# A change to a kernel

A Trainium2 kernel in raw Bass. Each change is traced through the code before it is run; then its result is given, and at the end why.

## The inputs

From the reference program:

~~~python
kernel_name = 'mk_adj_ffn_d1_adj_256_5d840a'
~~~

The reference program's inputs, by name, type and shape:

~~~text
x: float32 [4096, 256]
adj: int32 [4096, 4096]
L0_gnn_W: float32 [4, 256, 64]
L0_gnn_a: float32 [4, 128, 1]
L0_ffn_ln1_w: float32 [256]
L0_ffn_ln2_w: float32 [256]
L0_ffn_wq: float32 [256, 256]
L0_ffn_wk: float32 [128, 256]
L0_ffn_wv: float32 [128, 256]
L0_ffn_wo: float32 [256, 256]
L0_ffn_router_w: float32 [8, 256]
L0_ffn_w1: float32 [8, 682, 256]
L0_ffn_w2: float32 [8, 256, 682]
L0_ffn_w3: float32 [8, 682, 256]
~~~

## The kernel

This version passes the check below. Parts that the changes do not touch are left out, as marked.

~~~python
from contextlib import ExitStack
import numpy as np
import concourse.bass as bass
from concourse import mybir
P = 128
N = 4096
C = 256
KC = C // P
NT = N // P
CH = 512
NC = N // CH
TPC = CH // P
H = 4
D = C // H
DA = D + 1
PARTS = 3
GW = PARTS * DA
KV = 2
VW = 2 * (D + 1)
QKW = 6 * P
E = 8
HID = 682
MF = HID // P
# ... lines 24 to 37 stand in the diff
ACT = mybir.ActivationFunctionType
AX = mybir.AxisListType
F32 = mybir.dt.float32
BF16 = mybir.dt.bfloat16
U32 = mybir.dt.uint32
F32R = mybir.dt.float32r
class Pool:
    def __init__(self, nc, ctx):
        self.nc, self.ctx, self.sems = nc, ctx, []
    def sb(self, name, shape, dt=F32):
        return self.ctx.enter_context(self.nc.sbuf_tensor(name, shape, dt))
    def bank(self, name, dt=F32, banks=1):
        cols = banks * (512 if dt == F32 else 1024)
        return self.ctx.enter_context(self.nc.psum_tensor(name, [P, cols], dt))
    def sem(self, name):
        if not self.sems:
            self.ctx.callback(self.clear)
        self.sems.append(self.nc.alloc_semaphore(name=name))
        return self.sems[-1]
# ... lines 57 to 59 left out
class Chain:
    def __init__(self, eng, sem):
        self.eng, self.sem, self.n = eng, sem, 0
    def step(self, ins):
        self.n += 1
        ins.then_inc(self.sem, 1)
        self.eng.wait_ge(self.sem, self.n)
def spread(ap, axis, count):
    ap = ap.unsqueeze(axis)
    shape = list(ap.shape)
    shape[axis] = count
    return ap.to_broadcast(shape)
def inverse_root(chain, v, root, y, t, roots_out, n):
    chain.eng.wait_ge(roots_out, n)
# ... lines 74 to 78 left out
def graph_prepare(nc, io, keep):
    with ExitStack() as ctx:
# ... lines 81 to 85 left out
        ident = m.sb("gp_ident", [P, P])
# ... lines 87 to 95 left out
        wh = m.sb("gp_wh", [P, NT, H, DA])
        rows = m.sb("gp_rows", [H, N])
# ... lines 98 to 139 left out
        stored = m.sem("gp_stored")
        block = ctx.enter_context(nc.Block())
        LOADS = 5
        def run(eng, pair):
            with eng.Fori(0, NT // 2 - 1) as i:
                pair(i, False)
            pair(NT // 2 - 1, True)
# ... lines 147 to 159 left out
        def _(pe):
            pe.wait_ge(loaded, 16 * LOADS)
            for k in range(KC):
                for h in range(H):
                    for s in range(2):
                        col = k * 2 * H + (1 - s) * H + h
# ... lines 166 to 169 left out
            def turn(b, done, kept):
                pe.wait_ge(xn_done, done)
                if kept is not None:
                    pe.wait_ge(xt_kept, kept)
                for k in range(KC):
                    last = pe.transpose(ps_t[b][:, k * P:(k + 1) * P], xn[:, b, k * P:(k + 1) * P], ident[:])
                last.then_inc(xn_turned, 1)
            def pair(i, last_pair):
# ... lines 178 to 199 left out
        def _(act):
# ... lines 201 to 204 left out
            def pair(i, last):
# ... lines 206 to 252 left out
        def _(dve):
# ... lines 254 to 267 left out
            def pair(i, last):
# ... lines 269 to 299 left out
def layer_norm_tail(chain, st, mu, var, tmp, var_done, raw_var=None):
# ... lines 301 to 314 left out
    STEPS = H * NP2
# ... lines 316 to 336 left out
        rows_in = [m.sem(f"ga_rows_in{h}") for h in range(H)]
        x_in = m.sem("ga_x_in")
        turned = m.sem("ga_turned")
# ... lines 340 to 346 left out
        stored = m.sem("ga_stored")
# ... lines 348 to 385 left out
                def turn(n):
                    q, k, b = n // (NP2 // 4), n % (NP2 // 4), n % AHEAD
                    if k == 0:
                        pe.wait_ge(adj_in[q], c * 16 + 16)
                    if n >= AHEAD:
                        pe.wait_ge(no_edge_kept[n % 2], c * (NP2 // 2) + (n - AHEAD) // 2 + 1)
                    for j in range(2):
                        for it in range(TPC):
                            last = pe.transpose(ps_t[b][:, j * CH + it * P:j * CH + (it + 1) * P],
                                                nat[:, q, it, (2 * k + j) * P:(2 * k + j + 1) * P], identb[:])
                    last.then_inc(turned, 1)
# ... lines 397 to 514 left out
def products(pe, out, lhs, rhs, start=True, stop=True, shared=False):
    n = len(lhs)
    for k in range(n):
        (lh, ll), (rh, rl) = lhs[k], rhs[k]
        pe.matmul(out, lh, rh, start=start and k == 0, stop=False, skip_group_check=shared)
        pe.matmul(out, lh, rl, start=False, stop=False, skip_group_check=shared)
        last = pe.matmul(out, ll, rh, start=False, stop=stop and k == n - 1, skip_group_check=shared)
    return last
def project_qkv(nc, io, keep):
    with ExitStack() as ctx:
# ... lines 525 to 527 left out
        raw = m.sb("pq_raw", [P, KC, QKW + P])
        wh = m.sb("pq_wh", [P, KC, QKW + P], F32R)
        wl = m.sb("pq_wl", [P, KC, QKW + P], F32R)
        ln1 = m.sb("pq_ln1", [P, KC])
        ident = m.sb("pq_ident", [P, P])
# ... lines 533 to 564 left out
        turned = m.sem("pq_turned")
# ... lines 566 to 578 left out
        stored = m.sem("pq_stored")
# ... lines 580 to 582 left out
        def run(eng, chunk):
            with eng.Fori(0, NC // 2 - 1) as pair:
                for b in range(2):
                    chunk(pair * 2 + b, b, pair, False)
            for b in range(2):
                chunk(NC - 2 + b, b, NC // 2 - 1, b == 1)
        @block.sync
        def _(sp):
            def load_trig(c, b):
                sp.dma_start(trig[b][:], io["trig"][:, :, bass.ds(c * CH, CH)]).then_inc(trig_in[b], 16)
            def chunk(c, b, pair, last):
# ... lines 594 to 597 left out
                at = bass.ds(c * CH, CH)
# ... lines 599 to 627 left out
        def _(act):
            def high_part(c, b):
                act.wait_ge(turned, c + 1)
                for k in range(KC):
                    act.activation(hh[b][:, k, :], ps_t[k][:], ACT.Copy, scale=ln1[:, k:k + 1]).then_inc(hh_done, 1)
# ... lines 633 to 652 left out
        def _(pe):
            def turn(c):
                pe.wait_ge(hn_done, c * TPC + TPC)
                for k in range(KC):
                    for it in range(TPC):
                        last = pe.transpose(ps_t[k][:, it * P:(it + 1) * P], hn[:, it, k * P:(k + 1) * P], ident[:])
                last.then_inc(turned, 1)
            def chunk(c, b, pair, last_chunk):
# ... lines 661 to 663 left out
                for j in range(3):
# ... lines 665 to 668 left out
                    for s, ps in ((0, ps_a), (1, ps_b)):
                        col = slice((2 * j + s) * P, (2 * j + s + 1) * P)
# ... lines 671 to 674 left out
                for it in range(TPC):
                    tok = slice(it * P, (it + 1) * P)
# ... lines 677 to 685 left out
        def _(dve):
# ... lines 687 to 691 left out
            def low_part(c, b):
                for k in range(KC):
                    dve.wait_ge(hh_done, c * KC + (k + 1))
                    dve.scalar_tensor_tensor(hl[b][:, k, :], ps_t[k][:], ln1[:, k:k + 1], hh[b][:, k, :].bitcast(F32), ALU.mult,
                                             ALU.subtract).then_inc(hl_done, 1)
            def chunk(c, b, pair, last):
                if not last:
                    dve.wait_ge(turned, c + 1)
                    normalise(c + 1)
                dve.wait_ge(trig_in[b], pair * 16 + 16)
                dve.wait_ge(moved[b], pair * (16 * MOVES))
                for j in range(3):
# ... lines 704 to 711 left out
                    dve.tensor_tensor(ta[:, j, :], ta[:, j, :], tb[:, j, :], ALU.add).then_inc(rope_done, 1)
                    dve.wait_ge(rope_done, c * 3 + (j + 1))
                    dve.wait_ge(rh_done, c * 3 + (j + 1))
                    dve.tensor_tensor(rl[b][:, j, :], ta[:, j, :], rh[b][:, j, :].bitcast(F32), ALU.subtract).then_inc(rl_done, 1)
                dve.wait_ge(vh_done, c + 1)
                vt = va[:, bass.ds(c * TPC, TPC), :, :].rearrange("p t g d -> p (t g) d")
                dve.tensor_tensor(vt[:, :, DA:DA + D], ps_v[:].rearrange("p (t g d) -> p (t g) d", g=KV, d=D),
                                  vt[:, :, 0:D].bitcast(F32), ALU.subtract).then_inc(vl_done, 1)
            dve.wait_ge(loaded, 16 * LOADS)
            dve.wait_ge(wh_done, 1)
            dve.tensor_tensor(wl[:], raw[:], wh[:].bitcast(F32), ALU.subtract).then_inc(wl_done, 1)
# ... lines 723 to 731 left out
            dve.tensor_scalar(mean_square[:], mean_square[:], 1e-6, None, ALU.add).then_inc(ms_done, 1)
            with dve.Fori(0, NT // 4) as i:
                for b in range(4):
                    t = i * 4 + b
                    dve.tensor_scalar(y[:, bass.ds(t, 1), :], y[:, bass.ds(t, 1), :], mu[:, bass.ds(t, 1)], rstd[:, bass.ds(t, 1)],
                                      ALU.subtract, ALU.mult).then_inc(y_done, 1)
# ... lines 738 to 740 left out
            low_part(0, 0)
            run(dve, chunk)
def sequence_attention(nc, io, keep):
    with ExitStack() as ctx:
        m = Pool(nc, ctx)
        identb = m.sb("sa_identb", [P, P], BF16)
        ident = m.sb("sa_ident", [P, P])
        late_k = m.sb("sa_late_k", [P, P], BF16)
# ... lines 749 to 755 stand in the diff
        qa = [m.sb(f"sa_qa{b}", [P, CH], F32R) for b in range(3)]
        qb = [m.sb(f"sa_qb{b}", [DA, CH], F32R) for b in range(3)]
        mx = [m.sb(f"sa_mx{b}", [P, TPC, NC]) for b in range(2)]
        m4 = [m.sb(f"sa_m4{b}", [P, TPC]) for b in range(2)]
        dg = m.sb("sa_dg", [P, TPC, P], F32R)
        ph = [m.sb(f"sa_ph{b}", [P, CH], F32R) for b in range(3)]
        pl = [m.sb(f"sa_pl{b}", [P, CH], F32R) for b in range(3)]
# ... lines 763 to 765 left out
        ps_n = [m.bank(f"sa_ps_n{b}") for b in range(2)]
# ... lines 767 to 769 left out
        ps_x = m.bank("sa_ps_x")
# ... lines 771 to 786 left out
        ph_done = m.sem("sa_ph_done")
        pl_done = m.sem("sa_pl_done")
# ... lines 789 to 793 left out
        stored = [m.sem(f"sa_stored{b}") for b in range(2)]
        block = ctx.enter_context(nc.Block())
        ROUNDS = [(c, b) for c in range(NC) for b in range(2)]
        R = len(ROUNDS)
        first = [[(it, kc, CH if kc < c else (it + 1) * P) for it in range(TPC) for kc in range(c + 1)] for c, _ in ROUNDS]
        second = [[(kt, max(0, kt - c * TPC) * P) for kt in range((c + 1) * TPC)] for c, _ in ROUNDS]
        first_before = [sum(map(len, first[:n])) for n in range(R + 1)]
        second_before = [sum(map(len, second[:n])) for n in range(R + 1)]
        FIRST, SECOND = first_before[R], second_before[R]
        assert FIRST % 2 == 0
        EARLY, MARGIN, BOOST = 5, 1, 2
        def ahead(n, i):
            within, all_ = spread_at(n) - MARGIN + 1 if len(second[n]) > 4 else 1, len(first[n + 1])
            def until(i):
                return 0 if i == 0 else min(all_, BOOST + i * (all_ - BOOST) // within)
# ... lines 809 to 816 stand in the diff
            sp.wait_ge(zeros_set, 1)
            with sp.Fori(0, KV) as g:
                for n, (c, b) in enumerate(ROUNDS):
                    sp.wait_ge(y_done, g * R + (n + 1))
# ... lines 821 to 827 stand in the diff
            sp.wait_ge(blanked, 16 * KV * len(BLANKED_AT))
        @block.gpsimd
        def _(pool):
            pool.memset(onesf[:], 1.0).then_inc(ones_set, 1)
            for tile, name in ((identb, "ident"), (late_k, "late_k"), (late_q, "late_q")):
                pool.dma_start(tile[:], io[name]).then_inc(cast_in, 16)
            with pool.Fori(0, KV) as g:
                rows = bass.ds(g * D, D)
                pool.wait_ge(p_used, g * SECOND)
                def load_kv(tiles, done):
                    at = slice(tiles.start * P, tiles.stop * P)
                    pool.dma_start(ks[0:D, at], io["k_high"][rows, at]).then_inc(done, 16)
                    pool.dma_start(ks[D:P, at], io["k_low"][rows, at]).then_inc(done, 16)
                    pool.dma_start(kb[0:D, at], io["k_high"][rows, at]).then_inc(done, 16)
                    pool.dma_start(va[:, tiles], io["va"][bass.ds(g, 1), :, tiles, :].rearrange("g p t d -> (g p) t d")).then_inc(done, 16)
                load_kv(slice(0, TPC), kv_first_in)
                for n, (c, b) in enumerate(ROUNDS):
                    if n >= 3:
                        pool.wait_ge(p_used, g * SECOND + second_before[n - 2])
                    head, at = bass.ds(g * (2 * D) + b * D, D), slice(c * CH, (c + 1) * CH)
                    pool.dma_start(qa[n % 3][0:D, :], io["q_high"][head, at]).then_inc(q_in[n % 3], 16)
                    pool.dma_start(qa[n % 3][D:P, :], io["q_high"][head, at]).then_inc(q_in[n % 3], 16)
                    pool.dma_start(qb[n % 3][0:D, :], io["q_low"][head, at]).then_inc(q_in[n % 3], 16)
# ... lines 851 to 853 left out
        def _(pe):
# ... lines 855 to 857 left out
            with pe.Fori(0, KV) as g:
                def first_pass(n, some):
# ... lines 860 to 863 left out
                    for i in some:
                        it, kc, cols = first[n][i]
                        step = first_before[n] + i
                        pe.wait_ge(part_max[step % 2], g * (FIRST // 2) + step // 2)
                        ps = ps_n[step % 2]
# ... lines 869 to 879 left out
                def scores(n, i):
                    c, _ = ROUNDS[n]
                    kt, lo = second[n][i]
                    step = second_before[n] + i
                    pe.wait_ge(pl_done, g * SECOND + max(0, step - 2))
                    ps, keys = ps_s[step % 3], slice(kt * P, (kt + 1) * P)
# ... lines 886 to 890 left out
                def weigh(n, i):
                    kt, lo = second[n][i]
# ... lines 893 to 933 left out
        def _(act):
# ... lines 935 to 940 left out
            with act.Fori(0, KV) as g:
# ... lines 942 to 949 left out
                def exps(n, i):
                    lo, step = second[n][i][1], second_before[n] + i
                    act.wait_ge(full_scored, g * SECOND + (step + 1))
                    act.activation(ps_s[step % 3][:, lo:CH], ps_s[step % 3][:, lo:CH], ACT.Exp, scale=D ** -0.5).then_inc(exp_done, 1)
                def high_part(n, i):
                    lo, step = second[n][i][1], second_before[n] + i
                    act.wait_ge(exp_done, g * SECOND + (step + 1))
                    act.wait_ge(p_used, g * SECOND + max(0, step - 2))
                    act.activation(ph[step % 3][:, lo:CH], ps_s[step % 3][:, lo:CH], ACT.Copy).then_inc(ph_done, 1)
# ... lines 959 to 969 left out
        def _(dve):
            dve.memset(zeros[:], 0.0).then_inc(zeros_set, 1)
            dve.wait_ge(const_in, 16)
            with dve.Fori(0, KV) as g:
                def maxima(n, some):
                    for i in some:
                        it, kc, cols = first[n][i]
# ... lines 977 to 988 left out
                def finish(n):
# ... lines 990 to 994 left out
                    dve.tensor_tensor(yo[n % 2][:], px[:, :, 0:D], spread(rec[:], 2, D), ALU.mult).then_inc(y_done, 1)
                maxima(0, range(len(first[0])))
                shift(0)
                for n in range(R):
                    for i, (kt, lo) in enumerate(second[n]):
                        step = second_before[n] + i
                        dve.wait_ge(ph_done, g * SECOND + (step + 1))
                        dve.tensor_tensor(pl[step % 3][:, lo:CH], ps_s[step % 3][:, lo:CH], ph[step % 3][:, lo:CH].bitcast(F32),
                                          ALU.subtract).then_inc(pl_done, 1)
# ... lines 1004 to 1010 left out
def join_and_route(nc, io, keep):
    with ExitStack() as ctx:
        m = Pool(nc, ctx)
        y = keep.y
        ident = m.sb("jr_ident", [P, P])
# ... lines 1016 to 1021 left out
        ln2 = m.sb("jr_ln2", [P, KC])
        plan = m.sb("jr_plan", [P, PLAN_COLS])
        before = m.sb("jr_before", [P, P], BF16)
# ... lines 1025 to 1039 left out
        first = m.sb("jr_first", [P, NT, E])
        second = m.sb("jr_second", [P, NT, E])
        pick = m.sb("jr_pick", [P, NT, E])
        chosen = m.sb("jr_chosen", [P, NT, E], BF16)
        top = m.sb("jr_top", [P, NT])
        within = m.sb("jr_within", [P, NT, E])
# ... lines 1046 to 1052 stand in the diff
        ended = m.sb("jr_ended", [P, SLOTS, E])
        owner = m.sb("jr_owner", [P, SLOTS])
        ps_t = [[m.bank(f"jr_ps_t{b}{k}") for k in range(KC)] for b in range(2)]
        ps_y = [m.bank(f"jr_ps_y{b}") for b in range(2)]
        ps_l = m.bank("jr_ps_l")
        ps_g = m.bank("jr_ps_g")
# ... lines 1059 to 1066 left out
        expert_in = [m.sem(f"jr_expert_in{b}") for b in range(2)]
# ... lines 1068 to 1096 left out
        def _(sp):
            sp.dma_start(wo[:], io["w_o"].rearrange("(k p) o -> p k o", p=P)).then_inc(loaded, 16)
            sp.dma_start(ident[:], io["ident"]).then_inc(loaded, 16)
            sp.dma_start(wr[:], io["w_r"].rearrange("(k p) o -> p k o", p=P)).then_inc(loaded, 16)
            sp.dma_start(ln2[:], io["ln2"]).then_inc(loaded, 16)
            sp.dma_start(plan[:], io["plan"]).then_inc(loaded, 16)
# ... lines 1103 to 1134 left out
        def _(pe):
# ... lines 1136 to 1138 left out
            with pe.Fori(0, NC // 2) as i:
# ... lines 1140 to 1146 left out
                for b in range(2):
                    pe.wait_ge(ah_done, i * 2 + (b + 1))
                    pe.wait_ge(al_done, i * 2 + (b + 1))
                    for half in range(2):
                        pe.wait_ge(y2_done, i * 4 + max(0, 2 * b + half - 1))
                        for j in range(2):
                            tok = slice((2 * half + j) * P, (2 * half + j + 1) * P)
# ... lines 1154 to 1231 left out
        def _(dve):
# ... lines 1233 to 1236 left out
            with dve.Fori(0, NC // 2) as i:
# ... lines 1238 to 1242 left out
                for q in range(4):
                    dve.wait_ge(joined, i * 4 + (q + 1))
                    yt = y[:, bass.ds(i * 8 + 2 * q, 2), :]
                    dve.tensor_tensor(yt, yt, ps_y[q % 2][:].rearrange("p (t f) -> p t f", t=2), ALU.add).then_inc(y2_done, 1)
            dve.wait_ge(sq_done, NT // 2)
            dve.tensor_scalar(var[:], sq[:], 1.0 / C, 1e-6, ALU.mult, ALU.add).then_inc(ms_done, 1)
            inverse_root(chain, var[:], root[:], r2[:], tmp[:], root_done, 1)
            def normalise(c):
                tiles = slice(c * TPC, (c + 1) * TPC)
                dve.tensor_tensor(hn[:, tiles, :], y[:, tiles, :], spread(r2[:, tiles], 2, C), ALU.mult).then_inc(hn_done, 1)
            def keep_scores(c):
                dve.wait_ge(lt_turned, c + 1)
                dve.tensor_copy(lg[:, c * TPC:(c + 1) * TPC, :], ps_g[:, 0:TPC * E].rearrange("p (t e) -> p t e", e=E)).then_inc(lg_kept, 1)
# ... lines 1256 to 1270 left out
            dve.tensor_tensor(lg[:], lg[:], spread(one[:], 2, E), ALU.subtract).then_inc(shifted, 1)
# ... lines 1272 to 1283 left out
            chain.step(dve.scalar_tensor_tensor(w8[:], first[:], -2.0, w8[:], ALU.mult, ALU.add))
            choose(second)
            chain.step(dve.tensor_tensor(pick[:], second[:], first[:], ALU.add))
# ... lines 1287 to 1289 left out
            chain.step(dve.tensor_copy(of_tile[:].rearrange("p t e -> p (t e)"), ps_g[:, 0:NT * E]))
            old = of_tile
            for n in range(NT.bit_length() - 1):
                new, far = upto[n % 2], 1 << n
                chain.step(dve.tensor_copy(new[:, 0:far, :], old[:, 0:far, :]))
# ... lines 1295 to 1301 stand in the diff
            chain.step(dve.tensor_tensor(ended[:], spread(end[:], 1, SLOTS), spread(plan[:, SLOT], 2, E), ALU.is_le))
            chain.step(dve.tensor_reduce(owner[:], ended[:], AX.X, ALU.add))
# ... lines 1304 to 1310 stand in the diff
                chain.step(dve.tensor_tensor(pick[:], old[:], mine[:], ALU.mult))
                chain.step(dve.tensor_reduce(place[:], pick[:], AX.X, ALU.add))
                dve.tensor_copy(keep.place[:, r, :], place[:]).then_inc(places_done, 1)
                dve.wait_ge(places_done, r + 1)
            chain.step(dve.tensor_reduce(one[:], w8[:], AX.X, ALU.add))
            chain.step(dve.tensor_scalar(one[:], one[:], 1e-9, None, ALU.add))
            chain.step(dve.reciprocal(one[:], one[:]))
            for r, mine in enumerate((first, second)):
                chain.step(dve.tensor_tensor(pick[:], lg[:], mine[:], ALU.mult))
                chain.step(dve.tensor_reduce(top[:], pick[:], AX.X, ALU.add))
                chain.step(dve.tensor_tensor(keep.share[:, r, :], top[:], one[:], ALU.mult))
            dve.wait_ge(expert_high, 1)
            dve.tensor_tensor(keep.wl[0][:], keep.raw[0][:], keep.wh[0][:].bitcast(F32), ALU.subtract).then_inc(expert_low, 1)
def gather_expert(pool, io, keep, slot):
# ... lines 1325 to 1349 stand in the diff
        xl_done = m.sem("ex_xl_done")
        expert_in = [m.sem(f"ex_expert_in{b}") for b in range(2)]
        high_split = m.sem("ex_high_split")
        low_split = m.sem("ex_low_split")
        up_done = m.sem("ex_up_done")
        silu_done = m.sem("ex_silu_done")
# ... lines 1356 to 1523 stand in the diff
        m = Pool(nc, ctx)
        y = keep.y
        got = [[m.sb(f"cb_got{b}{r}", [P, C]) for r in range(2)] for b in range(RING)]
        row_in = [[m.sem(f"cb_row_in{b}{r}") for r in range(2)] for b in range(RING)]
        half = m.sem("cb_half")
        added = m.sem("cb_added")
        stored = m.sem("cb_stored")
        block = ctx.enter_context(nc.Block())
        @block.gpsimd
        def _(pool):
            for t in range(NT):
                if t >= RING:
                    pool.wait_ge(added, t - RING + 1)
                for r in range(2):
                    pool.indirect_dma_start(got[t % RING][r][:], None, io["expert_rows"],
                                            bass.IndirectOffsetOnAxis(keep.place[:, r, t:t + 1], 0)).then_inc(row_in[t % RING][r], 16)
        @block.vector
        def _(dve):
            for t in range(NT):
                for r, done in enumerate((half, added)):
                    dve.wait_ge(row_in[t % RING][r], 16 * (t // RING + 1))
                    if r == 1:
                        dve.wait_ge(half, t + 1)
                    dve.scalar_tensor_tensor(y[:, t, :], got[t % RING][r][:], keep.share[:, r, t:t + 1], y[:, t, :],
                                             ALU.mult, ALU.add).then_inc(done, 1)
        @block.sync
        def _(sp):
            for c in range(NC):
                sp.wait_ge(added, (c + 1) * TPC)
                to = io["out"][c * CH:(c + 1) * CH, :].rearrange("(t p) f -> p t f", p=P)
                sp.dma_start(to, y[:, c * TPC:(c + 1) * TPC, :]).then_inc(stored, 16)
            sp.wait_ge(stored, 16 * NC)
class Keep:
    pass
# ... lines 1558 to 1564 stand in the diff
    scratch(nc, io)
    keep = Keep()
    with ExitStack() as ctx:
        g = Pool(nc, ctx)
        keep.s1 = g.sb("s1", [P, NT, H])
        keep.s2 = g.sb("s2", [P, NT, H])
        keep.e1 = g.sb("e1", [P, NT, H])
        keep.f1 = g.sb("f1", [P, NT, H])
        keep.mean = g.sb("mean_wh", [P, C])
        keep.ge = g.sb("ge", [P, NT * H, GW], BF16)
        keep.gf = g.sb("gf", [P, NT * H, GW], BF16)
        graph_prepare(nc, io, keep)
        graph_attention(nc, io, keep)
    keep = Keep()
    with ExitStack() as ctx:
        g = Pool(nc, ctx)
        keep.y = g.sb("y", [P, NT, C])
        project_qkv(nc, io, keep)
        sequence_attention(nc, io, keep)
        keep.place = g.sb("place", [P, 2, NT], U32)
        keep.share = g.sb("share", [P, 2, NT])
        keep.owner_row = g.sb("owner_row", [P, SLOTS], U32)
        keep.raw = [g.sb(f"expert_raw{b}", [P, EW]) for b in range(2)]
        keep.wh = [g.sb("expert_high0", [P, EW], F32R)]
        keep.wl = [g.sb("expert_low0", [P, EW], F32R)]
# ... lines 1590 to 1594 left out
def lay_out(inputs):
    def given(name):
        return np.asarray(inputs[name])
    def turned(w):
# ... lines 1599 to 1606 left out
    up = np.zeros((E, C, UPW), w1.dtype)
    for t in range(MF):
        rows = slice(t * P, (t + 1) * P)
# ... lines 1610 to 1613 left out
    down = np.zeros((E, MT * P, C), w2.dtype)
    down[:, :HID] = w2.transpose(0, 2, 1)
    w_experts = np.zeros((E, P, EW), w1.dtype)
    for k in range(KC):
        w_experts[:, :, k * UPW:(k + 1) * UPW] = up[:, k * P:(k + 1) * P]
    w_experts[:, :, KC * UPW:KC * UPW + MT * C] = down.reshape(E, MT, P, C).transpose(0, 2, 1, 3).reshape(E, P, MT * C)
    inv_freq = 1.0 / 10000.0 ** (np.arange(0, D, 2, dtype=np.float32) / D)
    freqs = np.outer(np.arange(N, dtype=np.float32), inv_freq)
    emb = np.concatenate([freqs, freqs], axis=-1)
    cos, sin = np.cos(emb).T, np.sin(emb).T
    sin = np.concatenate([-sin[:D // 2], sin[D // 2:]])
    trig = np.stack([np.tile(cos, (P // D, 1)), np.tile(sin, (P // D, 1))], axis=1).astype(np.float32)
# ... lines 1626 to 1632 stand in the diff
    arrays = {
        "x": given("x"),
        "adj": given("adj"),
        "w_cat": w.transpose(1, 0, 2).reshape(C, C),
        "w_t": w.transpose(0, 2, 1),
        "a_t": a.reshape(H, 2, D).transpose(2, 0, 1).reshape(D, 2 * H),
        "w_qkv": np.concatenate(pieces, axis=1),
        "ln1": given("L0_ffn_ln1_w").reshape(KC, P).T,
        "ln2": given("L0_ffn_ln2_w").reshape(KC, P).T,
# ... lines 1642 to 1658 left out
    io = {name: nc.dram_tensor(name, a.shape, mybir.dt.from_np(a.dtype), kind="ExternalInput").ap() for name, a in arrays.items()}
# ... lines 1660 to 1662 left out
~~~

## The check

Each version is built for the chip and then run in the instruction-level simulator with its race detector on. The run must end, and the outputs must be finite and agree with the reference within bounds. A version can fail by a data race, a semaphore race, a deadlock, NaN or inf, wrong values, a read of memory that it has not written, or a refusal by the build. The simulator fills memory that was never written with NaN and refuses most reads of bytes that still belong to an earlier tile. The race detector takes semaphore waits and drains, with what follows from them, as order. Queue order serves between TensorE's matmuls and transposes, except in the row-tile case below; on another engine it does not order a compute instruction's write after an earlier compute instruction's read, whatever the distance. It also counts as data races, when nothing orders them, two engines on one PSUM bank and 32-partition quadrant, reads included; two matmuls from different row tiles of one tiling mode into one bank and quadrant; and two Pool instructions in which different Q7 cores both read or both write the same 16 partitions, the cores being counted from each operand's start partition. A wait on an engine's compute instruction covers its earlier compute instructions. Most reads of SBUF or PSUM bytes last written under another tensor's name are refused, padding included.

## Change 1, to the kernel above

~~~diff
--- before.py
+++ after.py
@@ -24,14 +24,15 @@
 MR = HID - MF * P
 UPW = MF * 2 * P + 64 + MR
 MT = MF + 1
-PIECES = MT - 1
-EW = (KC * UPW + MT * C + PIECES - 1) // PIECES * PIECES
-SLOTS = 2 * N // CH + E - 1
+EW = KC * UPW + MT * C
+TOK = 256
+NS = N // TOK
+SLOTS = 2 * N // TOK + E - 1
 RANK = slice(0, E)
-EDGES = slice(E, E + NC)
-UPTO = slice(E + NC, E + NC + E * E)
-SLOT = slice(E + NC + E * E, E + NC + E * E + SLOTS)
-ROW = slice(E + NC + E * E + SLOTS, E + NC + E * E + SLOTS + 1)
+EDGES = slice(E, E + NS)
+UPTO = slice(E + NS, E + NS + E * E)
+SLOT = slice(E + NS + E * E, E + NS + E * E + SLOTS)
+ROW = slice(E + NS + E * E + SLOTS, E + NS + E * E + SLOTS + 1)
 PLAN_COLS = ROW.stop
 SLOPE = 0.2
 ALU = mybir.AluOpType
@@ -749,7 +750,7 @@
         late_q = m.sb("sa_late_q", [P, P], BF16)
         onesf = m.sb("sa_onesf", [P, P])
         ones = m.sb("sa_ones", [P, DA], F32R)
-        zeros = m.sb("sa_zeros", [P, SLOTS * CH * C // (P * 4)])
+        zeros = m.sb("sa_zeros", [P, SLOTS * TOK * C // (P * 6)])
         ks = m.sb("sa_ks", [P, N], F32R)
         kb = m.sb("sa_kb", [DA, N], F32R)
         va = m.sb("sa_va", [P, NT, VW], F32R)
@@ -809,8 +810,8 @@
             return range(until(i), until(i + 1))
         def spread_at(n):
             return len(second[n]) - (EARLY if len(second[n]) > 4 else 3)
-        BLANKED_AT = (7, 11)
-        BLANK = SLOTS * CH // KV // len(BLANKED_AT)
+        BLANKED_AT = (7, 9, 11)
+        BLANK = SLOTS * TOK // KV // len(BLANKED_AT)
         @block.sync
         def _(sp):
             sp.dma_start(ident[:], io["ident"]).then_inc(const_in, 16)
@@ -821,7 +822,7 @@
                     sp.dma_start(io["ya"][c * CH:(c + 1) * CH, bass.ds(g * (2 * D) + b * D, D)].rearrange("(t p) d -> p t d", p=P),
                                  yo[n % 2][:]).then_inc(stored[n % 2], 16)
                     if n in BLANKED_AT:
-                        at = g * (SLOTS * CH // KV) + BLANKED_AT.index(n) * BLANK
+                        at = g * (SLOTS * TOK // KV) + BLANKED_AT.index(n) * BLANK
                         sp.dma_start(io["sorted_rows"][bass.ds(at, BLANK), :].rearrange("(p r) f -> p (r f)", p=P), zeros[:]).then_inc(blanked, 16)
             for b in range(2):
                 sp.wait_ge(stored[b], 8 * KV * R)
@@ -1046,7 +1047,7 @@
         of_tile = m.sb("jr_of_tile", [P, NT, E])
         upto = [m.sb(f"jr_upto{b}", [P, NT, E]) for b in range(2)]
         place = m.sb("jr_place", [P, NT])
-        over = m.sb("jr_over", [P, E, NC])
+        over = m.sb("jr_over", [P, E, NS])
         slots = m.sb("jr_slots", [P, E])
         sums = m.sb("jr_sums", [P, E, E])
         end = m.sb("jr_end", [P, E])
@@ -1295,7 +1296,7 @@
                 chain.step(dve.tensor_tensor(new[:, far:, :], old[:, far:, :], old[:, 0:NT - far, :], ALU.add))
                 old = new
             count = old[:, NT - 1, :]
-            chain.step(dve.tensor_tensor(over[:], spread(count, 2, NC), spread(plan[:, EDGES], 1, E), ALU.is_gt))
+            chain.step(dve.tensor_tensor(over[:], spread(count, 2, NS), spread(plan[:, EDGES], 1, E), ALU.is_gt))
             chain.step(dve.tensor_reduce(slots[:], over[:], AX.X, ALU.add))
             chain.step(dve.tensor_tensor(sums[:], spread(slots[:], 1, E), plan[:, UPTO].rearrange("p (a b) -> p a b", b=E), ALU.mult))
             chain.step(dve.tensor_reduce(end[:], sums[:], AX.X, ALU.add))
@@ -1304,7 +1305,7 @@
             chain.step(dve.tensor_scalar(owner[:], owner[:], E - 1.0, float(P), ALU.min, ALU.mult))
             dve.tensor_tensor(keep.owner_row[:], owner[:], plan[:, ROW].to_broadcast([P, SLOTS]), ALU.add).then_inc(owners_done, 1)
             chain.step(dve.tensor_tensor(end[:], end[:], slots[:], ALU.subtract))
-            chain.step(dve.scalar_tensor_tensor(old[:], spread(end[:], 1, NT), float(CH), old[:], ALU.mult, ALU.add))
+            chain.step(dve.scalar_tensor_tensor(old[:], spread(end[:], 1, NT), float(TOK), old[:], ALU.mult, ALU.add))
             chain.step(dve.tensor_tensor(old[:], old[:], of_tile[:], ALU.subtract))
             chain.step(dve.tensor_tensor(old[:].rearrange("p t e -> p (t e)"), old[:].rearrange("p t e -> p (t e)"), ps_l[:, 0:NT * E], ALU.add))
             for r, mine in enumerate((first, second)):
@@ -1325,25 +1326,28 @@
     return pool.indirect_dma_start(keep.raw[slot % 2][:], None, io["w_experts"],
                                    bass.IndirectOffsetOnAxis(keep.owner_row[:, slot:slot + 1], 0))
 def experts(nc, io, keep):
-    PIECE = EW // PIECES
-    TURN_AT = MT - 3
+    TT = TOK // P
+    UNITS = MT // 2
+    STEPS = SLOTS * UNITS
+    PER_SLOT = 2 * UNITS
     with ExitStack() as ctx:
         m = Pool(nc, ctx)
         ident = m.sb("ex_ident", [P, P])
         ln2 = m.sb("ex_ln2", [P, KC])
-        rows = [m.sb(f"ex_rows{b}", [P, TPC, C]) for b in range(2)]
-        xh = [m.sb(f"ex_xh{b}", [P, KC, CH], F32R) for b in range(2)]
-        xl = [m.sb(f"ex_xl{b}", [P, KC, CH], F32R) for b in range(2)]
-        silu = [m.sb(f"ex_silu{b}", [P, CH]) for b in range(2)]
-        prod = [m.sb(f"ex_prod{b}", [P, CH]) for b in range(2)]
-        ph = [m.sb(f"ex_ph{b}", [P, CH], F32R) for b in range(3)]
-        pl = [m.sb(f"ex_pl{b}", [P, CH], F32R) for b in range(3)]
-        out = [m.sb(f"ex_out{b}", [P, TPC, C]) for b in range(2)]
+        rows = [m.sb(f"ex_rows{b}", [P, TT, C]) for b in range(2)]
+        xh = [m.sb(f"ex_xh{b}", [P, KC, TOK], F32R) for b in range(2)]
+        xl = [m.sb(f"ex_xl{b}", [P, KC, TOK], F32R) for b in range(2)]
+        silu = [m.sb(f"ex_silu{b}", [P, 2, TOK]) for b in range(2)]
+        prod = [m.sb(f"ex_prod{b}", [P, 2, TOK]) for b in range(2)]
+        ph = [m.sb(f"ex_ph{b}", [P, 2, TOK], F32R) for b in range(3)]
+        pl = [m.sb(f"ex_pl{b}", [P, 2, TOK], F32R) for b in range(3)]
+        out = [m.sb(f"ex_out{b}", [P, TT, C]) for b in range(2)]
         ps_g = [m.bank(f"ex_ps_g{b}") for b in range(2)]
         ps_u = [m.bank(f"ex_ps_u{b}") for b in range(2)]
-        ps_o = [m.bank(f"ex_ps_o{b}") for b in range(TPC // 2)]
+        ps_o = m.bank("ex_ps_o")
         ps_x = [m.bank(f"ex_ps_x{k}") for k in range(KC)]
         loaded = m.sem("ex_loaded")
+        blank = m.sem("ex_blank")
         rows_in = [m.sem(f"ex_rows_in{b}") for b in range(2)]
         turned = m.sem("ex_turned")
         xh_done = m.sem("ex_xh_done")
@@ -1356,168 +1360,195 @@
         prod_done = m.sem("ex_prod_done")
         ph_done = m.sem("ex_ph_done")
         pl_done = m.sem("ex_pl_done")
-        used = m.sem("ex_used")
-        out_act = m.sem("ex_out_act")
-        out_dve = m.sem("ex_out_dve")
+        down_done = m.sem("ex_down_done")
+        out_done = m.sem("ex_out_done")
         stored = [m.sem(f"ex_stored{b}") for b in range(2)]
         block = ctx.enter_context(nc.Block())
-        assert MT % 2 == 0 and MT % 3 == 0
-        assert SLOTS % 2 == 1
+        assert MT % 2 == 0
+        def cols(mt):
+            return P if mt < MF else 64 + MR
         def tall(mt):
             return P if mt < MF else MR
-        def run(eng, slot):
-            with eng.Fori(0, SLOTS // 2) as pair:
-                for b in range(2):
-                    slot(pair * 2 + b, b, pair, False)
-            slot(SLOTS - 1, 0, SLOTS // 2, True)
+        def up_weights(w, j):
+            first, last = 2 * j, 2 * j + 1
+            lo, hi = first * 2 * P, last * 2 * P + (2 * P if last < MF else 64 + MR)
+            return w[:, 0:KC * UPW].rearrange("p (k c) -> p k c", k=KC)[:, :, lo:hi]
+        def down_weights(w, j):
+            return w[:, KC * UPW + 2 * j * C:KC * UPW + (2 * j + 2) * C]
+        def two(tile):
+            return tile[:].rearrange("p (t f) -> p t f", t=2)
         @block.sync
         def _(sp):
-            def load(s, b):
-                sp.dma_start(rows[b][:], io["sorted_rows"][bass.ds(s * CH, CH), :].rearrange("(t p) f -> p t f", p=P)).then_inc(rows_in[b], 16)
-            def slot(s, b, pair, last):
-                if not last:
-                    sp.wait_ge(turned, s * KC)
-                    load(s + 1, 1 - b)
-                sp.wait_ge(out_act, s + 1)
-                sp.wait_ge(out_dve, s + 1)
-                sp.dma_start(io["expert_rows"][bass.ds(s * CH, CH), :].rearrange("(t p) f -> p t f", p=P), out[b][:]).then_inc(stored[b], 16)
+            def load(s):
+                sp.dma_start(rows[s % 2][:], io["sorted_rows"][s * TOK:(s + 1) * TOK, :].rearrange("(t p) f -> p t f", p=P)).then_inc(rows_in[s % 2], 16)
             sp.dma_start(ident[:], io["ident"]).then_inc(loaded, 16)
             sp.dma_start(ln2[:], io["ln2"]).then_inc(loaded, 16)
-            load(0, 0)
-            run(sp, slot)
-            sp.wait_ge(stored[0], 16 * (SLOTS // 2 + 1))
+            load(0)
+            load(1)
+            for s in range(SLOTS):
+                if s + 2 < SLOTS:
+                    sp.wait_ge(turned, s + 1)
+                    load(s + 2)
+                sp.wait_ge(out_done, s + 1)
+                sp.dma_start(io["expert_rows"][s * TOK:(s + 1) * TOK, :].rearrange("(t p) f -> p t f", p=P), out[s % 2][:]).then_inc(stored[s % 2], 16)
+            sp.wait_ge(stored[0], 16 * ((SLOTS + 1) // 2))
             sp.wait_ge(stored[1], 16 * (SLOTS // 2))
         @block.gpsimd
         def _(pool):
+            for b in range(2):
+                pool.memset(prod[b][:], 0.0).then_inc(blank, 1)
             for s in range(2, SLOTS):
-                pool.wait_ge(low_split, (s - 2) * PIECES)
+                if s > 2:
+                    pool.wait_ge(low_split, (s - 2) * PER_SLOT)
                 if s >= 4:
                     pool.wait_ge(expert_in[s % 2], 16 * (s // 2 - 1))
                 gather_expert(pool, io, keep, s).then_inc(expert_in[s % 2], 16)
         @block.tensor
         def _(pe):
-            def turn(s, b, pair, k):
-                if k == 0:
-                    pe.wait_ge(rows_in[b], pair * 16 + 16)
-                for it in range(TPC):
-                    last = pe.transpose(ps_x[k][:, it * P:(it + 1) * P], rows[b][:, it, k * P:(k + 1) * P], ident[:])
+            def turn(s):
+                pe.wait_ge(rows_in[s % 2], 16 * (s // 2 + 1))
+                if s > 0:
+                    pe.wait_ge(xl_done, s)
+                for k in range(KC):
+                    for it in range(TT):
+                        last = pe.transpose(ps_x[k][:, it * P:(it + 1) * P], rows[s % 2][:, it, k * P:(k + 1) * P], ident[:])
                 last.then_inc(turned, 1)
-            def up(b, mt):
-                if mt < MF:
-                    parts = ((ps_g[mt % 2][:], mt * 2 * P, P), (ps_u[mt % 2][:], (mt * 2 + 1) * P, P))
-                else:
-                    parts = ((ps_g[mt % 2][0:64 + MR, :], mt * 2 * P, 64 + MR),)
-                for ps, at, cols in parts:
-                    last = products(pe, ps, [(keep.wh[b][:, k * UPW + at:k * UPW + at + cols],
-                                              keep.wl[b][:, k * UPW + at:k * UPW + at + cols]) for k in range(KC)],
-                                    [(xh[b][:, k, :], xl[b][:, k, :]) for k in range(KC)])
+            def up(u):
+                s, j = u // UNITS, u % UNITS
+                b = s % 2
+                if j == 0:
+                    pe.wait_ge(xl_done, s + 1)
+                if s > 0:
+                    pe.wait_ge(low_split, (s - 1) * PER_SLOT + 2 * j + 1)
+                if u >= 2:
+                    pe.wait_ge(prod_done, u - 1)
+                for half in range(2):
+                    mt = 2 * j + half
+                    at = slice(half * TOK, (half + 1) * TOK)
+                    parts = ((ps_g, mt * 2 * P), (ps_u, (mt * 2 + 1) * P)) if mt < MF else ((ps_g, mt * 2 * P),)
+                    for ps, col in parts:
+                        n = cols(mt)
+                        last = products(pe, ps[u % 2][0:n, at], [(keep.wh[b][:, k * UPW + col:k * UPW + col + n],
+                                                                  keep.wl[b][:, k * UPW + col:k * UPW + col + n]) for k in range(KC)],
+                                        [(xh[b][:, k, :], xl[b][:, k, :]) for k in range(KC)])
                 last.then_inc(up_done, 1)
-            def down(b, mt):
-                n, at = tall(mt), KC * UPW + mt * C
-                for it in range(TPC):
-                    tok = slice(it * P, (it + 1) * P)
-                    last = products(pe, ps_o[it // 2][:, (it % 2) * C:(it % 2 + 1) * C], [(ph[mt % 3][0:n, tok], pl[mt % 3][0:n, tok])],
-                                    [(keep.wh[b][0:n, at:at + C], keep.wl[b][0:n, at:at + C])],
-                                    start=mt == 0 and it % 2 == 0, stop=mt == MT - 1, shared=True)
-                last.then_inc(used, 1)
-            def slot(s, b, pair, last):
-                for mt in range(MT):
-                    if mt + 1 < MT:
-                        pe.wait_ge(prod_done, s * MT + mt)
-                        up(b, mt + 1)
-                    elif not last:
-                        pe.wait_ge(low_split, s * PIECES + PIECES)
-                        pe.wait_ge(xl_done, s * KC + 2 * KC)
-                        pe.wait_ge(prod_done, s * MT + mt)
-                        up(1 - b, 0)
-                    if mt == TURN_AT and not last:
-                        for k in range(KC):
-                            turn(s + 1, 1 - b, pair + b, k)
-                    if mt == 0:
-                        pe.wait_ge(out_act, s)
-                        pe.wait_ge(out_dve, s)
-                    pe.wait_ge(pl_done, s * MT + (mt + 1))
-                    down(b, mt)
+            def down(u):
+                s, j = u // UNITS, u % UNITS
+                b = s % 2
+                pe.wait_ge(pl_done, u + 1)
+                if s > 0:
+                    pe.wait_ge(low_split, (s - 1) * PER_SLOT + 2 * j + 2)
+                    if j == 0:
+                        pe.wait_ge(out_done, s)
+                for half in range(2):
+                    mt = 2 * j + half
+                    n, at = tall(mt), KC * UPW + mt * C
+                    for it in range(TT):
+                        tok = slice(it * P, (it + 1) * P)
+                        last = products(pe, ps_o[:, it * C:(it + 1) * C], [(ph[u % 3][0:n, half, tok], pl[u % 3][0:n, half, tok])],
+                                        [(keep.wh[b][0:n, at:at + C], keep.wl[b][0:n, at:at + C])],
+                                        start=mt == 0 and it == 0, stop=mt == MT - 1, shared=True)
+                last.then_inc(down_done, 1)
             pe.wait_ge(loaded, 32)
-            for k in range(KC):
-                turn(0, 0, 0, k)
-            pe.wait_ge(xl_done, KC)
-            up(0, 0)
-            run(pe, slot)
+            turn(0)
+            up(0)
+            up(1)
+            for u in range(STEPS):
+                s, j = u // UNITS, u % UNITS
+                if j == 0 and s + 1 < SLOTS:
+                    turn(s + 1)
+                if u + 2 < STEPS:
+                    up(u + 2)
+                down(u)
         @block.scalar
         def _(act):
-            def hidden(base, mt):
-                act.wait_ge(up_done, base + (mt + 1))
-                if mt < MF:
-                    act.activation(silu[mt % 2][:], ps_g[mt % 2][:], ACT.Silu).then_inc(silu_done, 1)
+            def split_rows(s):
+                act.wait_ge(turned, s + 1)
+                for k in range(KC):
+                    act.activation(xh[s % 2][:, k, :], ps_x[k][:, 0:TOK], ACT.Copy, scale=ln2[:, k:k + 1]).then_inc(xh_done, 1)
+            def gate(u):
+                j = u % UNITS
+                act.wait_ge(up_done, u + 1)
+                if 2 * j + 1 < MF:
+                    act.activation(silu[u % 2][:], two(ps_g[u % 2]), ACT.Silu).then_inc(silu_done, 2)
                 else:
-                    act.activation(silu[mt % 2][64:64 + MR, :], ps_g[mt % 2][0:MR, :], ACT.Silu).then_inc(silu_done, 1)
-                act.wait_ge(prod_done, base + (mt + 1))
-                act.activation(ph[mt % 3][0:tall(mt), :], prod[mt % 2][0:tall(mt), :], ACT.Copy).then_inc(ph_done, 1)
-            def split_rows(s, b, k):
-                act.wait_ge(turned, s * KC + (k + 1))
-                act.activation(xh[b][:, k, :], ps_x[k][:], ACT.Copy, scale=ln2[:, k:k + 1]).then_inc(xh_done, 1)
-            def slot(s, b, pair, last):
-                for mt in range(MT):
-                    if mt > 0:
-                        hidden(s * MT, mt)
-                    if mt < PIECES and not last:
-                        if mt == 0:
-                            act.wait_ge(used, s * MT)
-                            act.wait_ge(expert_in[1 - b], pair * 16 + 16 * b)
-                        at = slice(mt * PIECE, (mt + 1) * PIECE)
-                        act.activation(keep.wh[1 - b][:, at], keep.raw[1 - b][:, at], ACT.Copy).then_inc(high_split, 1)
-                    if mt == TURN_AT + 1 and not last:
-                        for k in range(KC):
-                            split_rows(s + 1, 1 - b, k)
-                if not last:
-                    hidden(s * MT + MT, 0)
-                act.wait_ge(used, s * MT + MT)
-                act.wait_ge(stored[b], pair * 16)
-                act.activation(out[b][:, 0:2, :], ps_o[0][:].rearrange("p (t f) -> p t f", t=2), ACT.Copy).then_inc(out_act, 1)
+                    act.activation(silu[u % 2][:, 0, :], ps_g[u % 2][:, 0:TOK], ACT.Silu).then_inc(silu_done, 1)
+                    act.activation(silu[u % 2][64:64 + MR, 1, :], ps_g[u % 2][0:MR, TOK:2 * TOK], ACT.Silu).then_inc(silu_done, 1)
+            def high_part(u):
+                act.wait_ge(prod_done, u + 1)
+                if u >= 3:
+                    act.wait_ge(down_done, u - 2)
+                act.activation(ph[u % 3][:], prod[u % 2][:], ACT.Copy).then_inc(ph_done, 1)
+            def split_weights(s, j):
+                b = s % 2
+                if s >= 2:
+                    act.wait_ge(expert_in[b], 16 * (s // 2))
+                    act.wait_ge(up_done, (s - 2) * UNITS + j + 1)
+                    act.wait_ge(down_done, (s - 2) * UNITS + j + 1)
+                act.activation(up_weights(keep.wh[b], j), up_weights(keep.raw[b], j), ACT.Copy).then_inc(high_split, 1)
+                act.activation(down_weights(keep.wh[b], j), down_weights(keep.raw[b], j), ACT.Copy).then_inc(high_split, 1)
+            def keep_out(s):
+                act.wait_ge(down_done, (s + 1) * UNITS)
+                if s >= 2:
+                    act.wait_ge(stored[s % 2], 16 * (s // 2))
+                act.activation(out[s % 2][:], two(ps_o), ACT.Copy).then_inc(out_done, 1)
             act.wait_ge(loaded, 32)
-            for k in range(KC):
-                split_rows(0, 0, k)
-            hidden(0, 0)
-            run(act, slot)
+            act.wait_ge(blank, 2)
+            split_rows(0)
+            gate(0)
+            high_part(0)
+            for u in range(STEPS):
+                s, j = u // UNITS, u % UNITS
+                if j == 0 and s > 0:
+                    keep_out(s - 1)
+                if j == 0 and s + 1 < SLOTS:
+                    split_rows(s + 1)
+                if u + 1 < STEPS:
+                    gate(u + 1)
+                if s + 1 < SLOTS:
+                    split_weights(s + 1, j)
+                if u + 1 < STEPS:
+                    high_part(u + 1)
+            keep_out(SLOTS - 1)
         @block.vector
         def _(dve):
-            def hidden(base, mt):
-                n = tall(mt)
-                dve.wait_ge(silu_done, base + (mt + 1))
-                if mt < MF:
-                    dve.tensor_tensor(prod[mt % 2][:], silu[mt % 2][:], ps_u[mt % 2][:], ALU.mult).then_inc(prod_done, 1)
+            def split_rows(s):
+                for k in range(KC):
+                    dve.wait_ge(xh_done, s * KC + (k + 1))
+                    last = dve.scalar_tensor_tensor(xl[s % 2][:, k, :], ps_x[k][:, 0:TOK], ln2[:, k:k + 1],
+                                                    xh[s % 2][:, k, :].bitcast(F32), ALU.mult, ALU.subtract)
+                last.then_inc(xl_done, 1)
+            def gated(u):
+                j = u % UNITS
+                dve.wait_ge(silu_done, 2 * (u + 1))
+                if 2 * j + 1 < MF:
+                    dve.tensor_tensor(prod[u % 2][:], silu[u % 2][:], two(ps_u[u % 2]), ALU.mult).then_inc(prod_done, 1)
                 else:
-                    dve.tensor_tensor(prod[mt % 2][0:MR, :], silu[mt % 2][64:64 + MR, :], ps_g[mt % 2][64:64 + MR, :],
+                    dve.tensor_tensor(prod[u % 2][:, 0, :], silu[u % 2][:, 0, :], ps_u[u % 2][:, 0:TOK], ALU.mult)
+                    dve.tensor_tensor(prod[u % 2][0:MR, 1, :], silu[u % 2][64:64 + MR, 1, :], ps_g[u % 2][64:64 + MR, TOK:2 * TOK],
                                       ALU.mult).then_inc(prod_done, 1)
-                dve.wait_ge(ph_done, base + (mt + 1))
-                dve.tensor_tensor(pl[mt % 3][0:n, :], prod[mt % 2][0:n, :], ph[mt % 3][0:n, :].bitcast(F32),
-                                  ALU.subtract).then_inc(pl_done, 1)
-            def split_rows(s, b, k):
-                dve.wait_ge(xh_done, s * KC + (k + 1))
-                dve.scalar_tensor_tensor(xl[b][:, k, :], ps_x[k][:], ln2[:, k:k + 1], xh[b][:, k, :].bitcast(F32),
-                                         ALU.mult, ALU.subtract).then_inc(xl_done, 1)
-            def slot(s, b, pair, last):
-                for mt in range(MT):
-                    if mt > 0:
-                        hidden(s * MT, mt)
-                    if mt < PIECES and not last:
-                        at = slice(mt * PIECE, (mt + 1) * PIECE)
-                        dve.wait_ge(high_split, s * PIECES + (mt + 1))
-                        dve.tensor_tensor(keep.wl[1 - b][:, at], keep.raw[1 - b][:, at], keep.wh[1 - b][:, at].bitcast(F32),
-                                          ALU.subtract).then_inc(low_split, 1)
-                    if mt == TURN_AT + 1 and not last:
-                        for k in range(KC):
-                            split_rows(s + 1, 1 - b, k)
-                if not last:
-                    hidden(s * MT + MT, 0)
-                dve.wait_ge(used, s * MT + MT)
-                dve.wait_ge(stored[b], pair * 16)
-                dve.tensor_copy(out[b][:, 2:TPC, :], ps_o[1][:].rearrange("p (t f) -> p t f", t=2)).then_inc(out_dve, 1)
-            for k in range(KC):
-                split_rows(0, 0, k)
-            hidden(0, 0)
-            run(dve, slot)
+            def low_part(u):
+                dve.wait_ge(ph_done, u + 1)
+                dve.tensor_tensor(pl[u % 3][:], prod[u % 2][:], ph[u % 3][:].bitcast(F32), ALU.subtract).then_inc(pl_done, 1)
+            def split_weights(s, j):
+                b = s % 2
+                for n, of in enumerate((up_weights, down_weights)):
+                    dve.wait_ge(high_split, (s - 1) * PER_SLOT + 2 * j + n + 1)
+                    dve.tensor_tensor(of(keep.wl[b], j), of(keep.raw[b], j), of(keep.wh[b], j).bitcast(F32), ALU.subtract).then_inc(low_split, 1)
+            dve.wait_ge(blank, 2)
+            split_rows(0)
+            gated(0)
+            low_part(0)
+            for u in range(STEPS):
+                s, j = u // UNITS, u % UNITS
+                if j == 0 and s + 1 < SLOTS:
+                    split_rows(s + 1)
+                if u + 1 < STEPS:
+                    gated(u + 1)
+                if s + 1 < SLOTS:
+                    split_weights(s + 1, j)
+                if u + 1 < STEPS:
+                    low_part(u + 1)
 def combine(nc, io, keep):
     RING = 4
     with ExitStack() as ctx:
@@ -1558,7 +1589,7 @@
 def scratch(nc, io):
     for name, shape in (("s1_rows", [H, N]), ("x1", [N, C]), ("q_high", [C, N]), ("q_low", [C, N]), ("k_high", [KV * D, N]),
                         ("k_low", [KV * D, N]), ("va", [KV, P, NT, VW]), ("ya", [N, C]),
-                        ("sorted_rows", [SLOTS * CH, C]), ("expert_rows", [SLOTS * CH, C])):
+                        ("sorted_rows", [SLOTS * TOK, C]), ("expert_rows", [SLOTS * TOK, C])):
         if name not in io:
             io[name] = nc.dram_tensor(name, shape, F32, kind="Internal").ap()
 def build(nc, io):
@@ -1626,7 +1657,7 @@
     row = np.arange(P)
     plan = np.zeros((P, PLAN_COLS), np.float32)
     plan[:, RANK] = E - np.arange(E)
-    plan[:, EDGES] = CH * np.arange(NC)
+    plan[:, EDGES] = TOK * np.arange(NS)
     plan[:, UPTO] = np.tril(np.ones((E, E))).reshape(1, E * E)
     plan[:, SLOT] = np.arange(SLOTS)
     plan[:, ROW] = row[:, None]
~~~

### Trace

1. The diff in order.
 - Constants: `EW = KC * UPW + MT * C`; `TOK`=256, `NS`=16, `SLOTS`=39, and the plan column slices.
 - `sa_zeros`, `BLANKED_AT`, `BLANK`: the blanking of `sorted_rows` in six DMAs.
 - Routing: `jr_over` [P,E,NS], comparison with `NS` edges, places scaled by `TOK`.
 - `experts`: 256-token tiles, two hidden blocks per unit, one `ps_o` bank, new `blank`, `down_done`, `out_done`, loops unrolled, new waits.
 - `scratch` shapes and plan edges.

2. Constants. MF=5, MR=42, UPW=5·256+64+42=1386, MT=6, EW=2772+1536=4308. The host fills columns up to KC·UPW+MT·C=4308, so the width is exact. UNITS=3, STEPS=117, PER_SLOT=6. The largest counters are `silu_done` at 234 and `low_split` at 38·6=228.

3. Blanking. `sa_zeros` has 39·256·256/768=3328 columns. BLANK=9984//2//3=1664 rows, which is 13 rows per partition and 13·256=3328 columns. The starts are g·4992 + {0,1664,3328}, so the last block ends at 9984=SLOTS·TOK. The final wait is 16·2·3=96, the number of increments. The tile shrank from 5888 columns.

4. Routing. The count of edges 0,256,…,3840 below a count is ceil(count/256), and 16 edges reach 4096. The sum of ceilings is at most 32+7=39 slots. Places use `float(TOK)`, agreeing with the slot height. `owner` is clamped to E-1, so unused slots process blanked rows with finite weights. The scatter itself is left out.

5. PSUM and SBUF. The banks are ps_g 2, ps_u 2, ps_o 1, ps_x 2, which is 7. The expert tiles keep or halve their size. Does the second half's `start=True` in `up` spoil the first half in the same bank? The Trainium skill's PSUM page says `first_mm` clears bits, not data, over the bank and written quadrants. Half 0's group is closed (`stop` on its last product) before half 1 starts, so nothing is lost. In `down`, `start=mt == 0 and it == 0` clears the bank once; the `it`=1 columns find clear bits and overwrite, then accumulate. That is right for one open bank with two disjoint column groups.

6. Short last unit. For j=2, mt=5 writes `ps[u % 2][0:106, 256:512]`. `gate` takes the else branch (5<5 is false), reading columns 0:256 in full and rows 0:42 of the second half into silu rows 64:106. `gated` reads silu and ps_g at 64:106 and writes prod rows 0:42. The full-tile `high_part` also reads prod rows 42:128 of half 1: are they written? u=0 and u=1 fill both prod tiles, and `pool.memset(prod[b][:], 0.0)` did so before under the same name. `down` reads only `0:n` with n=42. `silu_done` gets 2 in either branch. An increment of 2 on a compute instruction: the Trainium skill's overview lists compute semaphores as incrementing by 1. That leaves a small doubt about the build; `then_inc` takes a value, and nothing printed refuses 2.

7. Weights. Slot s, j, n raises `low_split` to (s-1)·6+2j+n+1; `up` waits 2j+1 and `down` 2j+2, matching. j=2 covers up columns 1024:1386 and down columns for mt 4,5. Rewriting `wh[b]` for slot s waits `up_done` and `down_done` at (s-2)·3+j+1, the units that read these pieces. The `wl` write follows through `high_split`. From slot 1 on, DVE's older reads of `wh` precede those ups and downs through `low_split`.
 Gather: s=3 overwrites raw[1] after `low_split`≥6, slot 1 fully split; s=4 after 12, slot 2 split. ACT waits `expert_in[b]` 16·(s//2): s=2 gives 16, s=38 gives 304; even slots 2..38 make 19 gathers, 304. Slots 0 and 1 come from earlier code, partly left out; slot 0's `expert_low` is printed. The old loop's wait for slot 1 was `pair * 16 + 16 * b`=0 too, so raw[1] is expected there before this block.

8. Rows. `turn(s)` waits `xl_done`≥s, so both ps_x banks are free; ACT's reads precede via `xh_done`. `xl_done` sits on the k=1 instruction and covers k=0. While DVE reads ps_x[0], ACT reads ps_x[1], another bank. `xh[(s+1)%2]` is rewritten after `keep_out(s-1)` waits `down_done`≥3s, and ups of slot s-1 precede those downs on PE. Rows reload after `turned`≥s+1. DVE uses `ln2` without waiting `loaded`, but its `xh_done` wait follows ACT's `loaded` wait.

9. Hidden ring. `up(u)` waits `prod_done`≥u-1, so unit u-2's banks are read out by ACT and DVE. `silu[u%2]` is rewritten after `up_done` u+1, thus after `gated(u-2)`. `ph[u%3]` waits `down_done`≥u-2, i.e. down(u-3), which followed low_part(u-3). `pl[u%3]` follows through `ph_done`.

10. Is there a DVE write-after-read on prod? `low_part(u-2)` reads prod[u%2] and `gated(u)` writes it. PE gives nothing: up(u) is issued before down(u-2). Another path: the `prod_done`≥u wait in ACT's `high_part(u-1)` is met by `gated(u-1)`, which stands after `low_part(u-2)` on DVE and so covers it; its `ph_done` u is awaited by `low_part(u-1)`, before `gated(u)`. For u=2: low(0), gated(1), high(1), the wait of low(1), gated(2). Ordered. ACT's read of prod in `high_part(u-2)` precedes `gate(u)`, whose `silu_done` DVE awaits.

11. Output. `keep_out(s)` waits `down_done`≥3(s+1); `down` at j=0 waits `out_done`≥s, so ps_o never has two engines. `out[s%2]` waits `stored` 16·(s//2). The final waits are 320 and 304 for 20 even and 19 odd slots.

12. Deadlock trial at a slot edge, s=1. PE step 1 issues up(3): `xl_done`≥2 from split_rows(1) at step 0, `low_split`≥1 from step 0, `prod_done`≥2 from gated(1) at step 0. Step 2 issues up(4): `low_split`≥3 from DVE step 1, `prod_done`≥3; then down(2) with `pl_done`≥3 from DVE step 1. ACT step 3 `keep_out(0)` waits `down_done`≥3, that down. PE step 3: turn(2) needs rows, loaded by SP's s=0 iteration after `turned`≥1; up(5) needs `low_split`≥5 from DVE step 2; down(3) needs `out_done`≥1. On SP, the load for slot 3 stands behind `out_done`≥1, met at ACT step 3 and needed only at PE step 6. At the start, up(1) has no wait left. At the end, u=115,116 skip `up`, ACT skips `gate` at 116 and closes with `keep_out(38)`. No cycle.

13. Weighing. No fault was found on any schedule. The riskiest access is `gated(u)` overwriting prod after DVE's own earlier read, closed by `act.wait_ge(prod_done, u + 1)` in the preceding `high_part` with `dve.wait_ge(ph_done, u + 1)`. What remains is the increment by 2 and the omitted routing lines. The forecast is a pass.

Verdict before the run: it passes the check (chance of passing: 82 in 100).

### Result

The version passed the check. It also gave the right result on a Trainium2 chip.

## Why change 1 passed

A near version failed with a data race:

~~~text
PsumBankConflict: PSUM bank conflict (core 0): DVE READ(ex_ps_x) and the earlier Activation READ(ex_ps_x) both use PSUM bank 5, partitions 0-31, and nothing orders them: the earlier instruction is Activation instruction #2608 and engine DVE is only synchronized with Activation instructions through #2607.
Prior Instruction I-19787 : ACT Activation out=[dt.float32r@ex_xh0_set+256:[[512, 128], [1, 256]]] in=[dt.float32@ex_ps_x_set+256:[[512, 128], [1, 256]], 0, dt.float32@ex_ln2_set+1:[[2, 128], [1, 1]], 0] func=ActivationFunctionType.Copy  update:S[ex_xh_done]++1
[cut]
~~~

From that version to this one:

~~~diff
--- before.py
+++ after.py
@@ -1346,5 +1346,5 @@
         ps_u = [m.bank(f"ex_ps_u{b}") for b in range(2)]
         ps_o = m.bank("ex_ps_o")
-        ps_x = m.bank("ex_ps_x")
+        ps_x = [m.bank(f"ex_ps_x{k}") for k in range(KC)]
         loaded = m.sem("ex_loaded")
         blank = m.sem("ex_blank")
@@ -1412,5 +1412,5 @@
                 for k in range(KC):
                     for it in range(TT):
-                        last = pe.transpose(ps_x[:, k * TOK + it * P:k * TOK + (it + 1) * P], rows[s % 2][:, it, k * P:(k + 1) * P], ident[:])
+                        last = pe.transpose(ps_x[k][:, it * P:(it + 1) * P], rows[s % 2][:, it, k * P:(k + 1) * P], ident[:])
                 last.then_inc(turned, 1)
             def up(u):
@@ -1466,5 +1466,5 @@
                 act.wait_ge(turned, s + 1)
                 for k in range(KC):
-                    act.activation(xh[s % 2][:, k, :], ps_x[:, k * TOK:(k + 1) * TOK], ACT.Copy, scale=ln2[:, k:k + 1]).then_inc(xh_done, 1)
+                    act.activation(xh[s % 2][:, k, :], ps_x[k][:, 0:TOK], ACT.Copy, scale=ln2[:, k:k + 1]).then_inc(xh_done, 1)
             def gate(u):
                 j = u % UNITS
@@ -1516,5 +1516,5 @@
                 for k in range(KC):
                     dve.wait_ge(xh_done, s * KC + (k + 1))
-                    last = dve.scalar_tensor_tensor(xl[s % 2][:, k, :], ps_x[:, k * TOK:(k + 1) * TOK], ln2[:, k:k + 1],
+                    last = dve.scalar_tensor_tensor(xl[s % 2][:, k, :], ps_x[k][:, 0:TOK], ln2[:, k:k + 1],
                                                     xh[s % 2][:, k, :].bitcast(F32), ALU.mult, ALU.subtract)
                 last.then_inc(xl_done, 1)
~~~

The easiest place to break is the split of a new slot's rows, where ACT and DVE work on the two halves at once. DVE's `dve.wait_ge(xh_done, s * KC + (k + 1))` orders its read of half `k` only after ACT's read of that half. Nothing orders DVE's k=0 read against ACT's k=1 read.

In the near version both halves lay in one bank, `ps_x = m.bank("ex_ps_x")`. The message shows ACT #2608 reading `ex_ps_x_set+256` into `ex_xh0_set+256`, which is k=1, while DVE is synchronized through #2607. The DVE line is cut, so its k=0 read is likely rather than named.

This version uses `ps_x = [m.bank(f"ex_ps_x{k}") for k in range(KC)]`, so the unordered pair touches two banks; both reads of the same `k` stay ordered by `xh_done`. The next transposes are held by `pe.wait_ge(xl_done, s)`. Seven banks are used.

The deciding rule is in the check and the message: two engines on one bank and quadrant need order, reads included. The Trainium skill's PSUM page measures the same collision on trn2, ScalarE read against VectorE read at disjoint columns included. No chip run of the near version is shown.

The trace in hindsight. The forecast was right. Step 8 decided it with "another bank": that is what the near version lacked, though step 13 ranked the `prod` rewrite as riskiest. That rewrite is closed too, by the path step 10 gives.

Step 2 is false: "The largest counters are `silu_done` at 234 and `low_split` at 228" (shortened). `stored[0]` and `rows_in[0]` reach 16·20 = 320, and `expert_in[0]` takes 19 gathers here, 304; step 11 itself gives 320.

The result settles step 6's doubt: the build accepted `then_inc(silu_done, 2)`. Step 4 rested on the omitted scatter, and step 7 on omitted loading for slots 0 and 1; the pass supports both.

To carry over. When a change lets ACT and DVE work through a PSUM tile piece by piece with a semaphore per piece, check that pieces in flight together lie in different banks, because unordered reads of disjoint columns in one bank and quadrant still collide.
